# A change to a kernel

A Trainium2 kernel in raw Bass for eight cores. Each change is traced through the code before it is run; then its result is given, and at the end why.

## The inputs

From the reference program:

~~~python
kernel_name = 'mk_dlrm_tower_d1_rec_r8_9814b5'
~~~

The reference program's inputs, by name, type and shape, before any split over the cores:

~~~text
dense_ctx: float32 [2048, 16]
ids: int32 [2048, 40]
tbl_0: float32 [12500, 32]
tbl_1: float32 [1250, 32]
tbl_2: float32 [1000, 32]
tbl_3: float32 [12500, 32]
tbl_4: float32 [125000, 32]
tbl_5: float32 [125000, 32]
tbl_6: float32 [1000, 32]
tbl_7: float32 [125000, 32]
tbl_8: float32 [1250, 32]
tbl_9: float32 [1000, 32]
tbl_10: float32 [12500, 32]
tbl_11: float32 [1250, 32]
tbl_12: float32 [125000, 32]
tbl_13: float32 [12500, 32]
tbl_14: float32 [1250, 32]
tbl_15: float32 [1000, 32]
tbl_16: float32 [12500, 32]
tbl_17: float32 [12500, 32]
tbl_18: float32 [125000, 32]
tbl_19: float32 [12500, 32]
tbl_20: float32 [125000, 32]
tbl_21: float32 [1000, 32]
tbl_22: float32 [1000, 32]
tbl_23: float32 [1000, 32]
tbl_24: float32 [12500, 32]
tbl_25: float32 [12500, 32]
tbl_26: float32 [12500, 32]
tbl_27: float32 [1250, 32]
tbl_28: float32 [1000, 32]
tbl_29: float32 [1000, 32]
tbl_30: float32 [1000, 32]
tbl_31: float32 [12500, 32]
tbl_32: float32 [1000, 32]
tbl_33: float32 [1250, 32]
tbl_34: float32 [12500, 32]
tbl_35: float32 [1000, 32]
tbl_36: float32 [1000, 32]
tbl_37: float32 [1250, 32]
tbl_38: float32 [1000, 32]
tbl_39: float32 [12500, 32]
W_top1: float32 [796, 512]
b_top1: float32 [512]
W_top2: float32 [512, 256]
b_top2: float32 [256]
W_top3: float32 [256, 1]
L0_rec_W: float32 [780, 32, 32]
~~~

## The kernel

This version passes the check below. Lines that stand in the diff are not repeated here, as marked.

~~~python
# ... lines 1 to 3 stand in the diff
from concourse import mybir
from concourse.alu_op_type import AluOpType as ALU
F32 = mybir.dt.float32
I32 = mybir.dt.int32
ACT = mybir.ActivationFunctionType
CORES = 8
P = 128
FIELDS = 40
DIM = 32
PER = P // DIM
GROUPS = FIELDS // PER
BATCH = 2048
ROWS = BATCH // CORES
BT = ROWS // P
DENSE = 16
H1, H2 = 512, 256
M1, M2 = H1 // P, H2 // P
KIND = "HHGHGHGGGG"
HOT_AT = [n for n in range(GROUPS) if KIND[n] == "H"]
COLD_AT = [n for n in range(GROUPS) if KIND[n] == "G"]
HOT_GROUPS = len(HOT_AT)
SMALL = (2, 6, 9, 15, 21, 22, 23, 28, 29, 30, 32, 35, 36, 38, 1, 8, 11, 14, 27, 33)[:PER * HOT_GROUPS]
SMALL_ROWS = (1000,) * 14 + (1250,) * 6
HOT = len(SMALL)
GROUP_ROWS = [max(SMALL_ROWS[PER * g:PER * (g + 1)]) for g in range(HOT_GROUPS)]
LOW_BITS = [3 if rows <= 8 * P else 4 for rows in GROUP_ROWS]
LOW = [1 << bits for bits in LOW_BITS]
HIGH = [-(-rows // low) for rows, low in zip(GROUP_ROWS, LOW)]
PARTS = [low * DIM // P for low in LOW]
TABLE_COLS = [PER * low * DIM for low in LOW]
TABLE_AT = [sum(TABLE_COLS[:g]) for g in range(HOT_GROUPS + 1)]
COLD = tuple(f for f in range(FIELDS) if f not in SMALL)
ORDER = [0] * FIELDS
for _i, _n in enumerate(HOT_AT):
# ... lines 38 to 58 stand in the diff
UNITS = len(UNIT_LIST)
TWO_BLOCKS = 2 * P // (TILES * PER)
LAST = UNITS // TWO_BLOCKS * TWO_BLOCKS
ZBLOCKS = 2 * (UNITS // TWO_BLOCKS) + 1
SELS = P // (4 * PER)
assert UNITS - LAST == 2
def z_place(u, j):
    if u >= LAST:
        return ZBLOCKS - 1, DIM * j + PER * (u - LAST)
    r = u % TWO_BLOCKS
    return 2 * (u // TWO_BLOCKS) + j % 2, DIM * (2 * (r % 2) + j // 2) + PER * (r // 2)
FIRST_COL = []
_cols = 0
for _u in UNIT_LIST:
    if _u[0] == "quad":
        FIRST_COL.append(_cols if _u[2] == 0 else FIRST_COL[-1])
        _cols += 2 * P if _u[2] == 1 else 0
    else:
        FIRST_COL.append(_cols)
        _cols += TILES * P
W_COLS = _cols
PIECES = 3
def end_col(u):
    return FIRST_COL[u] + (2 if UNIT_LIST[u][0] == "quad" else TILES) * P
def tile_pairs(u):
    unit, out = UNIT_LIST[u], []
    for j in range(TILES):
        i, k = divmod(j, 2)
        if unit[0] == "quad":
            n, h = unit[1][k]
            q = 2 * unit[2] + i
            out.append((FIRST_COL[u] + P * k, [(q, PER * n + q, h, range(PER))]))
        elif unit[0] == "half":
# ... lines 92 to 99 stand in the diff
    if unit[0] == "quad":
        return max(n for n, _ in unit[1])
    return unit[1][0] if unit[0] == "half" else unit[1] + 1
PIECE_ENDS = []
for _p in range(PIECES):
    _want = W_COLS * (_p + 1) // PIECES
    PIECE_ENDS.append(min((end_col(u) for u in range(UNITS) if end_col(u) >= _want), default=W_COLS))
PIECE_ENDS[-1] = W_COLS
PIECE_OF = [min(p for p in range(PIECES) if PIECE_ENDS[p] >= end_col(u)) for u in range(UNITS)]
T_RING = 3
# ... lines 110 to 188 stand in the diff
DRAINS = [x for x in ORDERED if x[0] in ("drain_hot", "drain_units")]
DRAIN_OF = {}
for _i, _x in enumerate(DRAINS):
    if _x[0] == "drain_hot":
        DRAIN_OF[PRODUCT_OF["hot", _x[2], _x[3]]] = _i
    else:
        DRAIN_OF[PRODUCT_OF["unit", _x[1]]] = DRAIN_OF[PRODUCT_OF["unit", _x[1] + 1]] = _i
DRAIN_OF_UNITS = {x[1]: i for i, x in enumerate(DRAINS) if x[0] == "drain_units"}
DRAIN_NUMBER = {x[1:]: i for i, x in enumerate(DRAINS)}
ZOUTS = [x[1] for x in ORDERED if x[0] == "zout"]
# ... lines 199 to 204 stand in the diff
        def sb(name, shape, dt=F32):
            return ctx.enter_context(nc.sbuf_tensor(name, shape, dt))
        def ps(name, shape):
            return ctx.enter_context(nc.psum_tensor(name, shape, F32))
        def sem(name):
            return ctx.enter_context(nc.semaphore(name))
        idx = sb("idx", [P, BT, FIELDS], I32)
        low = sb("low", [P, HOT_GROUPS, PER * ROWS], I32)
        high = sb("high", [P, PER * ROWS], I32)
        one_hots = sb("one_hots", [P, 2, PER, ROWS])
        consts_sb = sb("consts_sb", [P, CONSTS])
        table = sb("table", [P, TABLE_AT[-1]])
        gathered = sb("gathered", [P, len(COLD_AT), BT, P])
        emb = sb("emb", [P, GROUPS, ROWS])
        w_sb = sb("w_sb", [P, W_COLS])
        prod = sb("prod", [P, PROD_RING, TILES, ROWS])
        z = sb("z", [P, ZBLOCKS, ROWS])
        dense_sb = sb("dense_sb", [DENSE, ROWS + H1])
        dense, w1_dense = dense_sb[:, 0:ROWS], dense_sb[:, ROWS:]
        middle_sb = sb("middle_sb", [P, len(LATE), ROWS])
        w1_sb = sb("w1_sb", [P, ZBLOCKS, H1])
        w2_sb = sb("w2_sb", [P, M1, H2])
        h1 = sb("h1", [P, M1, ROWS])
        h2 = sb("h2", [P, M2, ROWS])
        y = sb("y_sb", [1, ROWS])
        blank = sb("blank", [P, ROWS])
        blank2 = sb("blank2", [P, 1])
        pause = sb("pause", [P, PAUSE])
        ident = consts_sb[:, IDENT:IDENT + P]
        sel = consts_sb[:, SEL:SEL + SELS * DIM].rearrange("p (r m) -> p r m", r=SELS)
        fold = consts_sb[:, FOLD:FOLD + DIM]
        row_number = consts_sb[:, ROW:ROW + 1]
        low_number = consts_sb[:, LOWS:LOWS + max(PARTS)]
        b1_sb = consts_sb[:, B1:B1 + M1]
        b2_sb = consts_sb[:, B2:B2 + M2]
        w3_sb = consts_sb[:, W3:W3 + M2]
        t_ps = ps("t_ps", [P, T_RING, TILES, ROWS])
        h1_ps = ps("h1_ps", [P, M1 - len(LATE), ROWS])
        z_ps = ps("z_ps", [P, 2, ROWS])
        idx_loaded = sem("idx_loaded")
        hot_loaded = [sem(f"hot_loaded{g}") for g in range(HOT_GROUPS)]
        consts_loaded = sem("consts_loaded")
        table_loaded = [sem(f"table_loaded{g}") for g in range(HOT_GROUPS)]
        dense_loaded = sem("dense_loaded")
        w_loaded = [sem(f"w_loaded{p}") for p in range(PIECES)]
        w1_loaded = sem("w1_loaded")
        w2_loaded = sem("w2_loaded")
        gather_done = [sem(f"gather_done{i}") for i in range(len(COLD_AT))]
        paused = sem("paused")
        blank_ready = sem("blank_ready")
        low_ready = sem("low_ready")
        high_ready = sem("high_ready")
        hot_ready = sem("hot_ready")
        t_ready = sem("t_ready")
        p_ready = sem("p_ready")
        drained = sem("drained")
        turned = sem("turned")
        emb_ready = sem("emb_ready")
        z_out = sem("z_out")
        middle_ready = sem("middle_ready")
        middle_out = sem("middle_out")
        h1_ready = sem("h1_ready")
        late_ready = sem("late_ready")
        b1_ready = sem("b1_ready")
        a1_ready = sem("a1_ready")
        h2_ready = sem("h2_ready")
        a2_ready = sem("a2_ready")
        y_ready = sem("y_ready")
        y_copied = sem("y_copied")
        y_stored = sem("y_stored")
        block = ctx.enter_context(nc.Block())
        @block.sync
        def _(sp):
            def load_hot(g):
                own = slice(TABLE_AT[g], TABLE_AT[g + 1])
                sp.dma_start(low[:, g, :], hot_ids[g:g + 1, :].broadcast_to([P, PER * ROWS])).then_inc(hot_loaded[g], 16)
                if g == 0:
                    sp.dma_start(consts_sb[:, :], consts).then_inc(consts_loaded, 16)
                sp.dma_start(table[0:HIGH[g], own], hot_tables[0:HIGH[g], own]).then_inc(table_loaded[g], 16)
            def load_weights(p):
                first = PIECE_ENDS[p - 1] if p else 0
                sp.dma_start(w_sb[:, first:PIECE_ENDS[p]], weights[:, first:PIECE_ENDS[p]]).then_inc(w_loaded[p], 16)
            sp.dma_start(idx[:, :, :], ids).then_inc(idx_loaded, 16)
            load_hot(0)
            load_hot(1)
            load_weights(0)
            for g in range(2, HOT_GROUPS):
                load_hot(g)
            load_weights(1)
            sp.dma_start(dense_sb[:, :], dense_w).then_inc(dense_loaded, 16)
            sp.dma_start(w1_sb[:, :, :], w1).then_inc(w1_loaded, 16)
            load_weights(2)
            sp.dma_start(w2_sb[:, :, :], w2).then_inc(w2_loaded, 16)
        @block.gpsimd
        def _(pool):
            pool.wait_ge(idx_loaded, 16)
            for i, n in enumerate(COLD_AT):
                for q in range(PER):
                    k = PER * n + q
                    for t in range(BT):
                        nc.gpsimd.indirect_dma_start(
                            gathered[:, i, t, DIM * q:DIM * (q + 1)], None, tables[ORDER[k]],
                            bass.IndirectOffsetOnAxis(ap=idx[:, t, k:k + 1], axis=0),
                        ).then_inc(gather_done[i], 16)
                        before = BT * (PER * i + q) + t
                        if before:
                            pool.wait_ge(paused, before)
                        nc.gpsimd.memset(pause[:, :], 0.0).then_inc(paused, 1)
        @block.tensor
        def _(pe):
            def warm():
                pe.wait_ge(blank_ready, 1)
                for _ in range(WARM):
                    nc.tensor.matmul(z_ps[:, 0, :], blank[:, 0:P], blank[:, :], start=True, stop=True)
            def slot_free(s):
                if s < T_RING:
                    return
                what = SLOTS[s - T_RING]
                if what[0] == "turn":
                    pe.wait_ge(emb_ready, what[1] + 1)
                elif what[0] == "middle":
                    pe.wait_ge(middle_out, 1)
                else:
                    pe.wait_ge(p_ready, PRODUCT_OF[what] + 1)
            def fill_hot(s):
                _, g, part = SLOTS[s]
                slot_free(s)
                if part == 0:
                    pe.wait_ge(table_loaded[g], 16)
                    pe.wait_ge(hot_ready, g + 1)
                for q in range(PER):
                    col = TABLE_AT[g] + LOW[g] * DIM * q + P * part
                    last = nc.tensor.matmul(t_ps[:, s % T_RING, q, :], table[0:HIGH[g], col:col + P],
                                            one_hots[0:HIGH[g], g % 2, q, :], start=True, stop=True)
                last.then_inc(t_ready, 1)
            def drain_hot(s, g, part):
                i = PRODUCT_OF["hot", g, part]
                if part == 0:
                    slot_free(s)
                if (g, part) == (0, 0):
                    pe.wait_ge(consts_loaded, 16)
                pe.wait_ge(p_ready, i + 1)
                for q in range(PER):
                    last = nc.tensor.matmul(t_ps[DIM * q:DIM * (q + 1), s % T_RING, 0, :], fold,
                                            prod[:, i % PROD_RING, q, :], start=(part == 0), stop=(part == PARTS[g] - 1))
                last.then_inc(drained, 1)
            def turn(s, n):
                i = COLD_AT.index(n)
                slot_free(s)
                pe.wait_ge(gather_done[i], 16 * PER * BT)
                for t in range(BT):
                    last = nc.tensor.transpose(t_ps[:, s % T_RING, 0, P * t:P * (t + 1)], gathered[:, i, t, :], ident)
                last.then_inc(turned, 1)
# ... lines 358 to 391 stand in the diff
                    pe.wait_ge(z_out, u // TWO_BLOCKS)
                pe.wait_ge(p_ready, i[1] + 1)
                if u < LAST:
                    r = u % TWO_BLOCKS // 2
                    for c in range(4):
                        last = nc.tensor.matmul(z_ps[DIM * c:DIM * (c + 1), :, :], sel[:, r, :],
                                                prod[:, i[c // 2] % PROD_RING, 2 * (c % 2):2 * (c % 2) + 2, :],
                                                start=(r == 0), stop=(r == SELS - 1))
                else:
                    for r in range(2):
                        for j in range(TILES):
# ... lines 403 to 455 stand in the diff
                    last = nc.tensor.matmul(t_ps[0:1, s3 % T_RING, 0, :], w3_sb[:, k:k + 1], h2[:, k, :],
                                            start=(k == 0), stop=(k == M2 - 1))
                last.then_inc(y_ready, 1)
            for step, *a in ORDERED:
                if step == "warm":
                    warm()
                elif step == "fill_hot":
                    fill_hot(*a)
                elif step == "drain_hot":
# ... lines 465 to 482 stand in the diff
        def _(act):
            def emb_out(s, n):
                done = nc.scalar.copy(emb[:, n, :], t_ps[:, s % T_RING, 0, :])
                if KIND[n] == "H":
                    done._wait_ge(drained, DRAIN_NUMBER[s, HOT_AT.index(n), PARTS[HOT_AT.index(n)] - 1] + 1)
                else:
                    done._wait_ge(turned, COLD_AT.index(n) + 1)
                done.then_inc(emb_ready, 1)
            def zout(blocks):
                u = TWO_BLOCKS * (blocks[0] // 2 + 1) - 2 if len(blocks) == 2 else LAST
                n = len(blocks)
# ... lines 494 to 507 stand in the diff
                                                bias=b2_sb[:, m:m + 1])
                    done._wait_ge(h2_ready, m + 1)
                    done.then_inc(a2_ready, 1)
                done = nc.scalar.copy(y[0:1, :], t_ps[0:1, s3 % T_RING, 0, :])
                done._wait_ge(y_ready, 1)
                done.then_inc(y_copied, 1)
                act.wait_ge(y_copied, 1)
                act.dma_start(out, y[0:1, :]).then_inc(y_stored, 16)
            act.wait_ge(blank_ready, 1)
            nc.scalar.activation(blank2[:, :], blank[:, 0:1], ACT.Relu)
            act.wait_ge(consts_loaded, 16)
            for step, *a in ORDERED:
                if step == "out":
# ... lines 521 to 528 stand in the diff
        @block.vector
        def _(dve):
            def one_hot(g):
                if g >= 1:
                    dve.wait_ge(hot_ready, g)
                dve.wait_ge(hot_loaded[g], 16)
                nc.vector.tensor_scalar(high[:, :], low[:, g, :], LOW_BITS[g], None,
                                        ALU.logical_shift_right).then_inc(high_ready, 1)
                dve.wait_ge(high_ready, g + 1)
                nc.vector.tensor_scalar(low[:, g, :], low[:, g, :], LOW[g] - 1, None,
                                        ALU.bitwise_and).then_inc(low_ready, 1)
                if g == 0:
                    dve.wait_ge(consts_loaded, 16)
                if g >= 2:
                    dve.wait_ge(t_ready, PRODUCT_OF["hot", g - 2, PARTS[g - 2] - 1] + 1)
                nc.vector.tensor_scalar(one_hots[0:HIGH[g], g % 2, :, :].rearrange("p q b -> p (q b)"),
                                        high[0:HIGH[g], :], row_number[0:HIGH[g]], None, ALU.is_equal).then_inc(hot_ready, 1)
            def product(i):
                what, s = PRODUCTS[i], PRODUCT_SLOT[i]
                if what[0] == "hot":
                    done = product_hot(i, s, *what[1:])
                else:
                    done = product_unit(i, s, what[1])
                done._wait_ge(t_ready, i + 1)
                done.then_inc(p_ready, 1)
            def product_hot(i, s, g, part):
                if part == 0:
                    dve.wait_ge(low_ready, g + 1)
                return nc.vector.scalar_tensor_tensor(prod[:, i % PROD_RING, :, :].rearrange("p q b -> p (q b)"), low[:, g, :],
                                                      low_number[:, part:part + 1],
                                                      t_ps[:, s % T_RING, :, :].rearrange("p q b -> p (q b)"),
                                                      ALU.is_equal, ALU.mult)
            def product_unit(i, s, u):
                unit = UNIT_LIST[u]
                result, first = (x.rearrange("p (i k) b -> p i k b", i=2) for x in
                                 (prod[:, i % PROD_RING, :, :], t_ps[:, s % T_RING, :, :]))
                if unit[0] == "quad":
                    h, g = (x[1] for x in unit[1])
                    second = emb[:, h:g + 1:max(g - h, 1), :].unsqueeze(1)
# ... lines 568 to 580 stand in the diff
                if step == "one_hot":
# ... lines 582 to 594 stand in the diff
ROW = FOLD + DIM
LOWS = ROW + 1
B1 = LOWS + max(PARTS)
B2 = B1 + M1
W3 = B2 + M2
CONSTS = W3 + M2 + 3
def pair_number(i, j):
    return i * FIELDS - i * (i + 1) // 2 + (j - i - 1)
def pair_of(first, second):
    return pair_number(min(first, second), max(first, second)), first > second
def build(shapes):
    nc = bass.Bass("TRN2", target_bir_lowering=False)
    aps = {k: nc.dram_tensor(k, shape, mybir.dt.from_np(dtype), kind="ExternalInput").ap()
           for k, (shape, dtype) in shapes.items()}
    out = nc.dram_tensor("y", (1, ROWS), F32, kind="ExternalOutput").ap()
    tower(nc, aps["ids"], aps["hot_ids"], aps["consts"], aps["hot_tables"], aps["dense_w"],
          {f: aps[f"tbl_{f}"] for f in COLD}, aps["weights"], aps["w1"], aps["w2"], out)
    return nc
def kernel(**inputs):
    from concourse.bass_utils import run_bass_kernel_spmd
    a = {k: np.asarray(v) for k, v in inputs.items()}
    pairs = a["L0_rec_W"]
    turned = pairs.transpose(0, 2, 1)
    weights = np.zeros((PER, DIM, W_COLS // DIM, DIM), np.float32)
    w1 = np.zeros((P, ZBLOCKS, H1), np.float32)
    for u in range(UNITS):
        for j, (col, fields) in enumerate(tile_pairs(u)):
            block, row = z_place(u, j)
            for q, field, h, places in fields:
                for p in places:
                    k, is_turned = pair_of(ORDER[field], ORDER[PER * h + p])
                    weights[q, :, col // DIM + p, :] = turned[k] if is_turned else pairs[k]
                    w1[row + p, block] = a["W_top1"][k]
    consts = np.zeros((P, CONSTS), np.float32)
    consts[np.arange(P), IDENT + np.arange(P)] = 1.0
    for r in range(SELS):
        for p in range(PER):
            consts[DIM * p:DIM * (p + 1), SEL + DIM * r + PER * r + p] = 1.0
    consts[np.arange(P), FOLD + np.arange(P) % DIM] = 1.0
    consts[:, ROW] = np.arange(P)
    for part in range(max(PARTS)):
        consts[:, LOWS + part] = P // DIM * part + np.arange(P) // DIM
    consts[:, B1:B1 + M1] = a["b_top1"].reshape(M1, P).T
    consts[:, B2:B2 + M2] = a["b_top2"].reshape(M2, P).T
    consts[:, W3:W3 + M2] = a["W_top3"].reshape(M2, P).T
    hot_tables = np.zeros((P, TABLE_AT[-1]), np.float32)
    for i, f in enumerate(SMALL):
        g, q = divmod(i, PER)
        rows = np.zeros((HIGH[g] * LOW[g], DIM), np.float32)
        rows[:SMALL_ROWS[i]] = a[f"tbl_{f}"]
        col = TABLE_AT[g] + LOW[g] * DIM * q
        hot_tables[:HIGH[g], col:col + LOW[g] * DIM] = rows.reshape(HIGH[g], LOW[g] * DIM)
    shared = {
        "weights": weights.reshape(P, W_COLS),
        "w1": w1,
        "consts": consts,
        "hot_tables": hot_tables,
        "w2": np.ascontiguousarray(a["W_top2"].reshape(M1, P, H2).transpose(1, 0, 2)),
    }
    for f in COLD:
        shared[f"tbl_{f}"] = np.ascontiguousarray(a[f"tbl_{f}"])
    ids = a["ids"][:, list(ORDER)].reshape(CORES, BT, P, FIELDS).transpose(0, 2, 1, 3)
    hot_ids = a["ids"][:, list(SMALL)].reshape(CORES, ROWS, HOT_GROUPS, PER).transpose(0, 2, 3, 1)
    hot_ids = hot_ids.reshape(CORES, HOT_GROUPS, PER * ROWS)
    dense_t = a["dense_ctx"].reshape(CORES, ROWS, DENSE).transpose(0, 2, 1)
    dense_w = [np.concatenate([dense_t[c], a["W_top1"][-DENSE:]], axis=1) for c in range(CORES)]
    maps = [{**shared, "ids": np.ascontiguousarray(ids[c]), "hot_ids": np.ascontiguousarray(hot_ids[c]),
             "dense_w": np.ascontiguousarray(dense_w[c])}
            for c in range(CORES)]
    nc = build({k: (v.shape, v.dtype) for k, v in maps[0].items()})
    r = run_bass_kernel_spmd(nc, maps, core_ids=list(range(CORES)))
    return np.concatenate([r.results[c]["y"].reshape(ROWS, 1) for c in range(CORES)])
~~~

## The check

Each version is built for the chip and then run in the instruction-level simulator with its race detector on. The run must end, and the outputs must be finite and agree with the reference within bounds. A version can fail by a data race, a semaphore race, a deadlock, NaN or inf, wrong values, a read of memory that it has not written, or a refusal by the build. The simulator fills memory that was never written with NaN and refuses most reads of bytes that still belong to an earlier tile.

## Change 1, to the kernel above

~~~diff
--- before.py
+++ after.py
@@ -1,3 +1,4 @@
+import math
 from contextlib import ExitStack
 import numpy as np
 import concourse.bass as bass
@@ -38,21 +39,23 @@
     ORDER[PER * _n:PER * (_n + 1)] = SMALL[PER * _i:PER * (_i + 1)]
 for _i, _n in enumerate(COLD_AT):
     ORDER[PER * _n:PER * (_n + 1)] = COLD[PER * _i:PER * (_i + 1)]
-DIAGONAL = (((0, (1, 2)), (2, (3,)), (3, (0,))), ((1, (2, 3)),))
+DIAGONAL = (((0, (1, 2)), (1, (3,))), ((2, (1, 3)), (3, (0,))))
 TILES = 4
 def all_units():
     halves = [(n, h) for n in range(GROUPS) for h in range(n)]
     at = [[] for _ in range(GROUPS)]
-    waiting = []
+    waiting, diagonals = [], []
     for n in range(GROUPS):
         waiting += [(m, h) for m, h in halves if m == n]
         while len(waiting) > 1:
             two = sorted((waiting.pop(0), waiting.pop(0)), key=lambda x: x[1])
             at[n] += [("quad", two, 0), ("quad", two, 1)]
         if n % 2:
-            at[n].append(("diagonal", n - 1))
-    for half in waiting:
-        at[GROUPS - 1].append(("half", half))
+            diagonals.append(("diagonal", n - 1))
+        if len(diagonals) == 2:
+            at[n] += diagonals
+            diagonals = []
+    at[GROUPS - 1] += diagonals + [("half", half) for half in waiting]
     return at
 UNITS_AT = all_units()
 UNIT_LIST = [u for us in UNITS_AT for u in us]
@@ -92,8 +95,8 @@
             n, h = unit[1]
             out.append((FIRST_COL[u] + P * j, [(j, PER * n + j, h, range(PER))]))
         else:
-            n = unit[1] + i
-            out.append((FIRST_COL[u] + P * j, [(q, PER * n + q, n, places) for q, places in DIAGONAL[k]]))
+            n = unit[1] + k
+            out.append((FIRST_COL[u] + P * j, [(q, PER * n + q, n, places) for q, places in DIAGONAL[i]]))
     return out
 def last_group(u):
     unit = UNIT_LIST[u]
@@ -110,79 +113,164 @@
 PROD_RING = 8
 WARM = 8
 PAUSE = 240
-LATE = (2, 3)
+EARLY, LATE = (0, 1), (2, 3)
 MIDDLE = 4
-LAYER2_ORDER = (0, 2, 1, 3)
+HOT_IDS_AT = (15, 38, 64, 77)
+TABLES_AT = (34, 42, 67, 93)
+WEIGHTS_AT = (77, 105, 128)
+LAYER1_AT = 130
+GATHER_AT, GATHER_STEP = 17, 27
+START = 17
+MATMUL_TO_OTHER, TO_MATMUL = 0.6, 0.45
+ONE_HOT, PRODUCT, COPY, COPY2 = 5.1, 2.7, 1.2, 1.6
+class Plan:
+    def __init__(self):
+        self.order = [("warm",)]
+        self.slots = []
+        self.free = [0.0] * T_RING
+        self.pe, self.dve, self.act = START, 0.0, 0.0
+        self.emb = []
+        self.one_hot = []
+        self.filled = [0] * HOT_GROUPS
+        self.folded = [0] * HOT_GROUPS
+        self.hot_product = {}
+        self.fold_slot = {}
+        self.unit = 0
+        self.undrained = []
+        self.z_at = {}
+        self.z_free = 0.0
+        self.middle_out = None
+        layer1 = [("middle", k, m) for k in ("dense", *range(MIDDLE)) for m in LATE]
+        layer1 += [("early", k, m) for k in ("dense", *range(ZBLOCKS - 1)) for m in EARLY]
+        layer1 += [("late", k, m) for k in ("middle", *range(MIDDLE, ZBLOCKS - 1)) for m in LATE]
+        layer1 += [(kind, ZBLOCKS - 1, m) for kind, ms in (("early", EARLY), ("late", LATE)) for m in ms]
+        self.layer1 = layer1
+    def slot(self, *what):
+        self.slots.append(what)
+        return len(self.slots) - 1
+    def slot_at(self, ahead=0):
+        return max(self.free[(len(self.slots) + i) % T_RING] for i in range(ahead + 1))
+    def one_hots_before(self, time):
+        while len(self.one_hot) < HOT_GROUPS:
+            g = len(self.one_hot)
+            if g >= 2 and self.filled[g - 2] < PARTS[g - 2]:
+                return
+            start = max(self.dve, HOT_IDS_AT[g])
+            if start + ONE_HOT > time:
+                return
+            self.dve = start + ONE_HOT
+            self.one_hot.append(self.dve)
+            self.order.append(("one_hot", g))
+    def product(self, s):
+        self.dve = max(self.dve, self.pe + MATMUL_TO_OTHER) + PRODUCT
+        self.free[s % T_RING] = self.dve
+        return self.dve
+    def copied(self, length):
+        self.act = max(self.act, self.pe + MATMUL_TO_OTHER) + length
+        return self.act
+    def could_start(self):
+        out = []
+        hot = next((g for g in range(HOT_GROUPS) if self.folded[g] < PARTS[g]), None)
+        n = len(self.emb)
+        if hot is not None and HOT_AT[hot] == n:
+            filled, folded = self.filled[hot], self.folded[hot]
+            if filled < PARTS[hot] and filled - folded < 2:
+                self.one_hots_before(math.inf)
+                out.append((max(self.slot_at(), TABLES_AT[hot], self.one_hot[hot]), 1, ("fill_hot", hot, filled)))
+            if filled > folded and (folded or filled > 1):
+                ready = self.hot_product[hot, folded]
+                out.append((ready if folded else max(ready, self.slot_at()), 1, ("drain_hot", hot, folded)))
+        elif n < GROUPS:
+            i = COLD_AT.index(n)
+            out.append((max(self.slot_at(), GATHER_AT + GATHER_STEP * (i + 1)), 1, ("turn", n)))
+        u = self.unit
+        if u < UNITS and max(last_group(u), last_group(u + 1)) < n and len(self.undrained) < 2:
+            out.append((max(self.slot_at(1), self.emb[last_group(u)], self.emb[last_group(u + 1)],
+                            WEIGHTS_AT[PIECE_OF[u + 1]]), 0, ("fill_two", u)))
+        if self.undrained:
+            u, ready = self.undrained[0]
+            out.append((ready if u % TWO_BLOCKS else max(ready, self.z_free), 2, ("drain_units", u)))
+        if self.layer1:
+            kind, k, m = self.layer1[0]
+            ready = LAYER1_AT if k == "dense" else self.slot_at() if k == "middle" else self.z_at.get(k)
+            if kind == "early" and k == "dense":
+                ready = max(ready, self.middle_out)
+            if ready is not None and (k != "middle" or u == UNITS):
+                out.append((max(ready, LAYER1_AT), 3, ("layer1", kind, k, m)))
+        return [(max(self.pe, ready + TO_MATMUL), rank, step) for ready, rank, step in out if ready < math.inf]
+    def choose(self):
+        steps = self.could_start()
+        if not steps:
+            return None
+        first = min(steps, key=lambda x: (round(2 * x[0]), x[1]))
+        others = [x for x in steps if x[1] < 3]
+        if first[1] == 3 and others and first[0] + 1 > min(x[0] for x in others) + 0.7:
+            first = min(others, key=lambda x: (round(2 * x[0]), x[1]))
+        return first
+    def take(self, start, step):
+        kind, *a = step
+        if kind == "fill_hot":
+            g, part = a
+            self.one_hots_before(start + 4)
+            s = self.slot("hot", g, part)
+            self.pe = start + 4
+            self.order.append(("fill_hot", s))
+            self.hot_product[g, part] = self.product(s)
+            self.filled[g] += 1
+        elif kind == "drain_hot":
+            g, part = a
+            if part == 0:
+                self.fold_slot[g] = self.slot("turn", HOT_AT[g])
+                self.free[self.fold_slot[g] % T_RING] = math.inf
+            s = self.fold_slot[g]
+            self.pe = start + 1
+            self.order.append(("drain_hot", s, g, part))
+            self.folded[g] += 1
+            if self.folded[g] == PARTS[g]:
+                self.free[s % T_RING] = self.copied(COPY)
+                self.emb.append(self.act)
+                self.order.append(("out", s, HOT_AT[g]))
+        elif kind == "turn":
+            s = self.slot("turn", a[0])
+            self.pe = start + 1.4
+            self.free[s % T_RING] = self.copied(COPY)
+            self.emb.append(self.act)
+            self.order += [("turn", s, a[0]), ("out", s, a[0])]
+        elif kind == "fill_two":
+            u = a[0]
+            length = 2 if UNIT_LIST[u][0] == "quad" else 4
+            self.one_hots_before(start + length)
+            self.pe = start + length
+            s = [self.slot("unit", u), self.slot("unit", u + 1)]
+            self.order.append(("fill_two", s, u))
+            self.product(s[0])
+            self.undrained.append((u, self.product(s[1])))
+            self.unit += 2
+        elif kind == "drain_units":
+            u = self.undrained.pop(0)[0]
+            self.pe = start + 2
+            self.order.append(("drain_units", u))
+            if (u + 2) % TWO_BLOCKS == 0 or u + 2 == UNITS:
+                blocks = sorted({z_place(u, j)[0] for j in range(TILES)})
+                self.order.append(("zout", blocks))
+                self.z_free = self.copied(COPY2)
+                self.z_at.update({k: self.z_free for k in blocks})
+        else:
+            self.layer1.pop(0)
+            self.pe = start + 1
+            if a[1:] == ["middle", LATE[0]]:
+                self.slot("late")
+            self.order.append(step)
+            if a == ["middle", MIDDLE - 1, LATE[-1]]:
+                self.order.append(("middle_out",))
+                self.middle_out = self.copied(COPY2)
 def steps():
-    order = [("warm",), ("one_hot", 0), ("one_hot", 1)]
-    slots = []
-    products = []
-    waiting = []
-    layer1 = []
-    def slot(*what):
-        slots.append(what)
-        if what[0] in ("hot", "unit"):
-            products.append(what)
-        return len(slots) - 1
-    def drain_two():
-        u = waiting.pop(0)
-        waiting.pop(0)
-        order.append(("drain_units", u))
-        if (u + 2) % TWO_BLOCKS == 0 or u + 2 == UNITS:
-            blocks = sorted({z_place(u, j)[0] for j in range(TILES)})
-            order.append(("zout", blocks))
-            layer1.extend([("rest",)] + [("layer1", k, m) for k in blocks for m in range(M1) if m not in LATE])
-    def piece_of_layer1():
-        if layer1:
-            order.append(layer1.pop(0))
-    unit = 0
-    for n in range(GROUPS):
-        if KIND[n] == "H":
-            g = HOT_AT.index(n)
-            while len(waiting) > 1:
-                drain_two()
-            order += [("fill_hot", slot("hot", g, 0)), ("fill_hot", slot("hot", g, 1))]
-            s = slot("turn", n)
-            for part in range(PARTS[g]):
-                order.append(("drain_hot", s, g, part))
-                if part + 2 < PARTS[g]:
-                    order.append(("fill_hot", slot("hot", g, part + 2)))
-            order.append(("out", s, n))
-            if g + 2 < HOT_GROUPS:
-                order.append(("one_hot", g + 2))
-        else:
-            if n == GROUPS - 1:
-                order.append(("middle", slot("middle")))
-            s = slot("turn", n)
-            order += [("turn", s, n), ("out", s, n)]
-        if n + 1 < GROUPS and KIND[n + 1] == "H" and n < 1:
-            continue
-        ready = [u for m in range(n + 1) for u in range(UNITS) if u >= unit and UNIT_LIST[u] in UNITS_AT[m]]
-        while ready:
-            if UNIT_LIST[ready[0]][0] == "quad":
-                two = [ready.pop(0), ready.pop(0)]
-                order.append(("fill_two", [slot("unit", u) for u in two], two))
-            else:
-                two = [ready.pop(0)]
-                order.append(("fill_one", slot("unit", two[0]), two[0]))
-            unit += len(two)
-            while len(waiting) > 1:
-                drain_two()
-            piece_of_layer1()
-            piece_of_layer1()
-            waiting.extend(two)
-    while len(waiting) > 1:
-        drain_two()
-    last_ones = [x for x in layer1 if x != ("rest",)]
-    early = [x for x in last_ones if x[1] < ZBLOCKS - 1]
-    order[-2:-2] = early
-    order += last_ones[len(early):]
-    late = slot("late")
-    before_last = next(i for i, x in enumerate(order) if x == ("zout", [ZBLOCKS - 1])) - 1
-    order[before_last:before_last] = [("late_layer1", late, k, m) for k in range(MIDDLE, ZBLOCKS - 1) for m in LATE]
-    order += [("late_layer1", late, ZBLOCKS - 1, m) for m in LATE]
-    order.append(("layers23", slot("layer2"), slot("layer3")))
-    return order, slots, products
+    plan = Plan()
+    while (step := plan.choose()) is not None:
+        plan.take(step[0], step[2])
+    assert plan.unit == UNITS and not plan.undrained and not plan.layer1
+    plan.order.append(("layers23", plan.slot("layer2"), plan.slot("layer3")))
+    return plan.order, plan.slots, [what for what in plan.slots if what[0] in ("hot", "unit")]
 ORDERED, SLOTS, PRODUCTS = steps()
 PRODUCT_OF = {what: i for i, what in enumerate(PRODUCTS)}
 PRODUCT_SLOT = [SLOTS.index(what) for what in PRODUCTS]
@@ -199,6 +287,9 @@
 ZOUT_OF = {k: i for i, ks in enumerate(ZOUTS) for k in ks}
 assert [x[2] for x in ORDERED if x[0] == "out"] == list(range(GROUPS))
 FIRST_OF_GROUP = [u for u in range(UNITS) if last_group(u) > max([last_group(v) for v in range(u)], default=-1)]
+LATE_SLOT = SLOTS.index(("late",))
+_layer1 = [x[1:] for x in ORDERED if x[0] == "layer1" and x[2] not in ("dense", "middle")]
+FIRST_OF_Z = [x for i, x in enumerate(_layer1) if ZOUT_OF[x[1]] not in [ZOUT_OF[y[1]] for y in _layer1[:i]]]
 FIRST_OF_PIECE = [u for u in range(UNITS) if PIECE_OF[u] not in [PIECE_OF[v] for v in range(u)]]
 def tower(nc, ids, hot_ids, consts, hot_tables, dense_w, tables, weights, w1, w2, out):
     with ExitStack() as ctx:
@@ -358,34 +449,37 @@
             def tile(s, u, j):
                 col, fields = tile_pairs(u)[j]
                 q, f = fields[0][:2]
-                rows = slice(DIM * q, DIM * (q + 1)) if UNIT_LIST[u][0] == "quad" else slice(0, P)
-                return nc.tensor.matmul(t_ps[:, s % T_RING, j, :], w_sb[rows, col:col + P],
-                                        emb[rows, f // PER, :], start=True, stop=True)
+                rows = slice(DIM * q, DIM * (q + 1))
+                if UNIT_LIST[u][0] != "quad":
+                    rows = slice(P // 2 * (q // 2), P // 2 * (q // 2 + 1))
+                return nc.tensor.matmul(t_ps[:, s % T_RING, j, :], w_sb[rows, col:col + P], emb[rows, f // PER, :],
+                                        start=True, stop=True)
             def unit_ready(u):
                 if u in FIRST_OF_PIECE:
                     pe.wait_ge(w_loaded[PIECE_OF[u]], 16)
                 if u in FIRST_OF_GROUP:
                     pe.wait_ge(emb_ready, last_group(u) + 1)
-            def fill_one(s, u):
+            def fill_two(s, u):
                 unit_ready(u)
-                slot_free(s)
-                for j in range(TILES):
-                    last = tile(s, u, j)
-                last.then_inc(t_ready, 1)
-            def fill_two(s, u):
-                unit_ready(u[0])
-                unit_ready(u[1])
-                if s[0] >= T_RING and not SLOTS[s[0] - T_RING][0] == SLOTS[s[1] - T_RING][0] == "unit":
+                unit_ready(u + 1)
+                if s[0] >= T_RING and not {SLOTS[i - T_RING][0] for i in s} <= {"unit", "hot"}:
                     slot_free(s[0])
                 slot_free(s[1])
-                tile(s[0], u[0], 0)
-                tile(s[0], u[0], 2)
-                tile(s[1], u[1], 0)
-                tile(s[1], u[1], 2)
-                tile(s[0], u[0], 1)
-                tile(s[0], u[0], 3).then_inc(t_ready, 1)
-                tile(s[1], u[1], 1)
-                tile(s[1], u[1], 3).then_inc(t_ready, 1)
+                if UNIT_LIST[u][0] == "quad":
+                    tile(s[0], u, 0)
+                    tile(s[0], u, 2)
+                    tile(s[1], u + 1, 0)
+                    tile(s[1], u + 1, 2)
+                    tile(s[0], u, 1)
+                    tile(s[0], u, 3).then_inc(t_ready, 1)
+                    tile(s[1], u + 1, 1)
+                    tile(s[1], u + 1, 3).then_inc(t_ready, 1)
+                else:
+                    for i in range(2):
+                        tile(s[i], u + i, 0)
+                        tile(s[i], u + i, 2)
+                        tile(s[i], u + i, 1)
+                        tile(s[i], u + i, 3).then_inc(t_ready, 1)
             def drain_units(u):
                 i = PRODUCT_OF["unit", u], PRODUCT_OF["unit", u + 1]
                 if u % TWO_BLOCKS == 0 and u:
@@ -403,53 +497,45 @@
                             last = nc.tensor.matmul(z_ps[DIM * j:DIM * (j + 1), 0, :], sel[:, r, :],
                                                     prod[:, i[r] % PROD_RING, j, :], start=(r == 0), stop=(r == 1))
                 last.then_inc(drained, 1)
-            def layer1(k, m):
-                if m == 0:
-                    pe.wait_ge(z_out, ZOUT_OF[k] + 1)
-                if (k, m) == (0, 0):
+            def layer1(kind, k, m):
+                i = m % len(LATE)
+                into = t_ps[:, LATE_SLOT % T_RING, i, :] if kind == "late" else h1_ps[:, i, :]
+                if (kind, k, i) == ("middle", "dense", 0):
                     pe.wait_ge(w1_loaded, 16)
                     pe.wait_ge(dense_loaded, 16)
-                    for i in range(M1 - len(LATE)):
-                        nc.tensor.matmul(h1_ps[:, i, :], w1_dense[:, P * i:P * (i + 1)], dense,
-                                         start=(i == 0), stop=False, skip_group_check=True)
-                last = nc.tensor.matmul(h1_ps[:, m, :], w1_sb[:, k, P * m:P * (m + 1)], z[:, k, :],
-                                        start=False, stop=(k == ZBLOCKS - 1), skip_group_check=True)
-                if k == ZBLOCKS - 1 and m == M1 - len(LATE) - 1:
-                    last.then_inc(h1_ready, 1)
-            def middle(s):
-                slot_free(s)
-                for i, m in enumerate(LATE):
-                    nc.tensor.matmul(t_ps[:, s % T_RING, i, :], w1_dense[:, P * m:P * (m + 1)], dense,
-                                     start=(i == 0), stop=False, skip_group_check=True)
-                for k in range(MIDDLE):
-                    for i, m in enumerate(LATE):
-                        last = nc.tensor.matmul(t_ps[:, s % T_RING, i, :], w1_sb[:, k, P * m:P * (m + 1)], z[:, k, :],
-                                                start=False, stop=(k == MIDDLE - 1), skip_group_check=True)
-                last.then_inc(middle_ready, 1)
-            def late_layer1(s, k, m):
-                i = LATE.index(m)
-                if (k, i) == (MIDDLE, 0):
-                    slot_free(s)
-                    for j in range(len(LATE)):
-                        nc.tensor.matmul(t_ps[:, s % T_RING, j, :], ident, middle_sb[:, j, :],
-                                         start=(j == 0), stop=False, skip_group_check=True)
-                last = nc.tensor.matmul(t_ps[:, s % T_RING, i, :], w1_sb[:, k, P * m:P * (m + 1)], z[:, k, :],
-                                        start=False, stop=(k == ZBLOCKS - 1), skip_group_check=True)
-                if (k, m) == (ZBLOCKS - 1, LATE[-1]):
-                    last.then_inc(late_ready, 1)
+                if (kind, k, i) == ("early", "dense", 0):
+                    pe.wait_ge(middle_out, 1)
+                if (k, i) == ("middle", 0):
+                    slot_free(LATE_SLOT)
+                if k == "dense":
+                    pair = w1_dense[:, P * m:P * (m + 1)], dense
+                elif k == "middle":
+                    pair = ident, middle_sb[:, i, :]
+                else:
+                    pair = w1_sb[:, k, P * m:P * (m + 1)], z[:, k, :]
+                    if (kind, k, m) in FIRST_OF_Z:
+                        pe.wait_ge(z_out, ZOUT_OF[k] + 1)
+                done = nc.tensor.matmul(into, *pair, start=(k in ("dense", "middle") and i == 0),
+                                        stop=(k == (MIDDLE if kind == "middle" else ZBLOCKS) - 1), skip_group_check=True)
+                if (kind, k, m) == ("middle", MIDDLE - 1, LATE[-1]):
+                    done.then_inc(middle_ready, 1)
+                elif (kind, k) == ("early", ZBLOCKS - 1):
+                    done.then_inc(h1_ready, 1)
+                elif (kind, k) == ("late", ZBLOCKS - 1):
+                    done.then_inc(late_ready, 1)
             def layers23(s2, s3):
                 pe.wait_ge(w2_loaded, 16)
                 slot_free(s2)
                 slot_free(s3)
-                for k in LAYER2_ORDER:
+                for k in range(M1):
                     if k in LATE:
                         pe.wait_ge(b1_ready, LATE.index(k) + 1)
                     else:
                         pe.wait_ge(a1_ready, k + 1)
                     for m in range(M2):
                         last = nc.tensor.matmul(t_ps[:, s2 % T_RING, 2 * m, :], w2_sb[:, k, P * m:P * (m + 1)], h1[:, k, :],
-                                                start=(k == LAYER2_ORDER[0]), stop=(k == LAYER2_ORDER[-1]))
-                        if k == LAYER2_ORDER[-1]:
+                                                start=(k == 0), stop=(k == M1 - 1))
+                        if k == M1 - 1:
                             last.then_inc(h2_ready, 1)
                 for k in range(M2):
                     pe.wait_ge(a2_ready, k + 1)
@@ -465,18 +551,12 @@
                     drain_hot(*a)
                 elif step == "turn":
                     turn(*a)
-                elif step == "fill_one":
-                    fill_one(*a)
                 elif step == "fill_two":
                     fill_two(*a)
                 elif step == "drain_units":
                     drain_units(*a)
                 elif step == "layer1":
                     layer1(*a)
-                elif step == "middle":
-                    middle(*a)
-                elif step == "late_layer1":
-                    late_layer1(*a)
                 elif step == "layers23":
                     layers23(*a)
         @block.scalar
@@ -494,14 +574,14 @@
                 done = nc.scalar.copy(z[:, blocks[0]:blocks[0] + n, :], z_ps[:, 0:n, :])
                 done._wait_ge(drained, DRAIN_OF_UNITS[u] + 1)
                 done.then_inc(z_out, 1)
-            def middle(s):
-                done = nc.scalar.copy(middle_sb[:, :, :], t_ps[:, s % T_RING, 0:len(LATE), :])
+            def middle():
+                done = nc.scalar.copy(middle_sb[:, :, :], h1_ps[:, :, :])
                 done._wait_ge(middle_ready, 1)
                 done.then_inc(middle_out, 1)
             def layers123(s2, s3):
-                for m in range(M1 - len(LATE)):
+                for m in EARLY:
                     done = nc.scalar.activation(h1[:, m, :], h1_ps[:, m, :], ACT.Relu, bias=b1_sb[:, m:m + 1])
-                    done._wait_ge(h1_ready, 1)
+                    done._wait_ge(h1_ready, m + 1)
                     done.then_inc(a1_ready, 1)
                 for m in range(M2):
                     done = nc.scalar.activation(h2[:, m, :], t_ps[:, s2 % T_RING, 2 * m, :], ACT.Relu,
@@ -521,8 +601,8 @@
                     emb_out(*a)
                 elif step == "zout":
                     zout(*a)
-                elif step == "middle":
-                    middle(*a)
+                elif step == "middle_out":
+                    middle()
                 elif step == "layers23":
                     layers123(*a)
             act.wait_ge(y_stored, 16)
@@ -568,13 +648,13 @@
                 elif unit[0] == "half":
                     second = emb[:, unit[1][1]:unit[1][1] + 1, :].unsqueeze(1)
                 else:
-                    second = emb[:, unit[1]:unit[1] + 2, :].unsqueeze(2)
+                    second = emb[:, unit[1]:unit[1] + 2, :].unsqueeze(1)
                 return nc.vector.tensor_tensor(result, first, second.broadcast_to([P, 2, 2, ROWS]), ALU.mult)
             def layer1_out(s):
                 for i, m in enumerate(LATE):
                     done = nc.vector.tensor_scalar(h1[:, m, :], t_ps[:, s % T_RING, i, :], b1_sb[:, m:m + 1], 0.0,
                                                    ALU.add, ALU.max)
-                    done._wait_ge(late_ready, 1)
+                    done._wait_ge(late_ready, i + 1)
                     done.then_inc(b1_ready, 1)
             nc.vector.memset(blank[:, :], 0.0).then_inc(blank_ready, 1)
             for step, *a in ORDERED:
@@ -582,13 +662,11 @@
                     one_hot(*a)
                 elif step == "fill_hot":
                     product(PRODUCT_OF[SLOTS[a[0]]])
-                elif step == "fill_one":
-                    product(PRODUCT_OF[SLOTS[a[0]]])
                 elif step == "fill_two":
                     for s in a[0]:
                         product(PRODUCT_OF[SLOTS[s]])
                 elif step == "layers23":
-                    layer1_out(SLOTS.index(("late",)))
+                    layer1_out(LATE_SLOT)
 IDENT = 0
 SEL = IDENT + P
 FOLD = SEL + SELS * DIM
~~~

### Trace

1. Hunks in order, without judgement.
 - `import math`.
 - `DIAGONAL` and `all_units` regroup the diagonal units in pairs; this alters `UNIT_LIST`, `w_sb` columns and z rows.
 - `tile_pairs` swaps i and k for diagonals.
 - `EARLY`, the timing constants and `Plan` replace `steps()`; slots of `t_ps`, DVE order and Act order change.
 - `LATE_SLOT` and `FIRST_OF_Z` are added.
 - `tile` uses 64 rows for non-quad units; `fill_two` takes them too and `fill_one` goes.
 - `layer1` merges three functions; `h1_ps` now also holds the middle sums; `h1_ready` and `late_ready` are raised twice.
 - `layers23` uses natural order over `range(M1)`.
 - Act: `middle` copies from `h1_ps`; activation m waits `h1_ready` m+1.
 - DVE: the diagonal `second` uses `unsqueeze(1)`; `layer1_out` waits `late_ready` i+1.

2. Unit counts. There are 45 halves: 22 quad pairs make 44 units and one half remains. Five diagonals bring `UNITS` to 50. `TWO_BLOCKS` is 256/16 = 16, `LAST` is 48, and `ZBLOCKS` is 7. at[2] has 2 units, at[3] has 4 quads and diagonals 0 and 2, and at[4] has 4. Every list has even length. Units 48 and 49 are diagonal 8 and the half. Thus `fill_two(u)` with u, u+1 never splits a quad pair. The `assert UNITS - LAST == 2` closes it.

3. Diagonal values. Entry 0 gives pairs 01, 02, 13; entry 1 gives 21, 23, 30. All six pairs appear once. Tile j = 2i + k has group `unit[1] + k`, and `second = emb[:, unit[1]:unit[1] + 2, :].unsqueeze(1)` varies with k. For i=0 the nonzero weight rows are q 0 and 1 (partitions 0-63); for i=1 they are 64-127. `slice(P // 2 * (q // 2), ...)` selects exactly these. For the half, tile j has q=j, so rows 0-63 serve j 0,1 and 64-127 serve j 2,3. Values close.

4. Do two row tiles write one bank together? `t_ps` takes 4 KiB per slot, two banks: tiles 0,1 in the first, 2,3 in the second. In order 0, 2, 1, 3, the first bank gets only row tile 0 and the second only row tile 64. No such collision arises. Matmuls complete in program order, so the increment on tile 3 also covers tile 1.

5. Planner by hand. `PARTS` is 2, 2, 2, 4. One-hots 0 and 1 come first, then fill (0,0) at 34.45 and (0,1) at 38.45, with fold slot 2. One-hot 2 precedes fill (1,0). Its wait is `t_ready` 2, already issued by PE. One-hot 3 precedes fill (2,0) and waits `t_ready` 4, also from earlier fills. No cycle is found.

6. Could a pair of units take the two slots after group 3's fold slot, leaving the planner stuck? Fill (3,0) goes in slot 13 at 95.75, units 2,3 in slots 14,15 at 99.75, fill (3,1) in slot 16 at 103.5, and drain (3,0) opens fold slot 17 at 107.5. Next, fill (3,2) can start at 108.9 in slot 18; `fill_two` 4 needs slot 19 too, free at 111.15, hence 111.6. The hot fill wins. After that `slot_at(1)` is infinite for units, and fill (3,3) takes slot 19. The fold finishes.

7. Ring of 8 products. No printed DVE wait guards `prod`, so PE order must. Units undrained at a fill are under two pairs and `filled - folded < 2` for hot, so at most six products are outstanding. In the tightest stretch, units 2,3 are products 9,10, and hot (3,3) is product 13; product 17 is still far off. DVE waits `t_ready` i+1, which follows the older drains in PE's order. This closes for the traced stretch.

8. Slot reuse. `fill_two` skips `slot_free(s[0])` only if both old slots are "unit" or "hot"; `p_ready` for the later product covers the earlier. A turn slot forces both waits. The end is unit 48, unit 49, late, layer2, layer3 with a ring of 3, so "late" is never looked up in `PRODUCT_OF`.

9. Middle sums. `h1_ps` is 2×256 fp32, one 2 KiB bank. Start is set only for dense i=0, so i=1 overwrites cleared bits. Act copies after `middle_ready`, and early dense waits `middle_out`. z reads: (middle,0,2), (middle,2,2), (early,4,0), (early,6,0) wait `z_out` 1, 2, 3, 4. These close.

10. The two-step increments. The last layer-1 entries are (early,6,0), (early,6,1), (late,6,2), (late,6,3). `elif (kind, k) == ("early", ZBLOCKS - 1): done.then_inc(h1_ready, 1)` fires after m=0, giving value 1, before m=1 has completed. Act then runs `activation(h1[:, 0, :], h1_ps[:, 0, :], ...)` on `_wait_ge(h1_ready, 0 + 1)`. Is the PE finished with that bank? (early,6,1) is writing `h1_ps[:, 1, :]`, bytes 1024-2047 of the same bank, on all partitions. No wait stands between the two matmuls or between that write and the Act read. By the Trainium skill's PSUM page, TensorE writing and ScalarE reading one bank and quadrant at once collide even at disjoint columns.

11. The same on DVE. `late_ready` 1 follows (late,6,2), written at tile 0 of the late slot; `layer1_out` reads tile 0 while (late,6,3) writes tile 1. Tiles 0 and 1 share the slot's first bank. A second conflict arises. Layer 2 differs: `t_ps[:, s2 % T_RING, 2 * m, :]` puts m 0 and 1 in separate banks, so its per-m `h2_ready` is safe. The old code raised `h1_ready` and `late_ready` only after both columns were done.

12. Weighing. Units, planner, ring and middle sums close where traced. The `h1_ready` split comes first: the next matmul is queued directly behind the incrementing one, so Act's read is unordered with a PE write to the same bank, and overlap is nearly unavoidable. `late_ready` repeats it. The forecast is a PSUM bank conflict.

Verdict before the run: it fails with a data race (chance of passing: 12 in 100).

### Result

The version failed with a data race.

~~~text
PsumBankConflict: PSUM bank conflict (core 0): Activation READ(h1_ps) and the earlier PE WRITE(h1_ps) both use PSUM bank 6, partitions 0-31, and nothing orders them: the earlier instruction is PE instruction #436 and engine Activation is only synchronized with PE instructions through #435.
Prior Instruction I-815 :  PE Matmult out=[dt.float32@h1_ps_set+256:[[512, 128], [1, 256]]] in=[dt.float32@z_set+1536:[[1792, 128], [1, 256]], dt.float32@w1_sb_set+3200:[[3584, 128], [1, 128]]] start_tensor_calc=False stop_tensor_calc=True tile_size=(128, 128) tile_position=(0, 0)  update:S[h1_ready]++1
Current Instruction I-857 : ACT Activation wait:S[h1_ready]>=1 out=[dt.float32@h1_set:[[1024, 128], [1, 256]]] in=[dt.float32@h1_ps_set:[[512, 128], [1, 256]], dt.float32@consts_sb_set+421:[[432, 128], [1, 1]], 1, 0] func=ActivationFunctionType.Relu  update:S[a1_ready]++1
~~~

## Trying a fix

Step 10 found this fault: I-815, PE #436, is (early,6,1) writing `h1_ps` column 256, while I-857 waits for `h1_ready` 1, given by #435. Step 11 names its twin on `late_ready`. Each semaphore should rise once, after its bank's last write.

~~~diff
--- before.py
+++ after.py
@@ -520,7 +520,7 @@
                 if (kind, k, m) == ("middle", MIDDLE - 1, LATE[-1]):
                     done.then_inc(middle_ready, 1)
-                elif (kind, k) == ("early", ZBLOCKS - 1):
+                elif (kind, k, m) == ("early", ZBLOCKS - 1, EARLY[-1]):
                     done.then_inc(h1_ready, 1)
-                elif (kind, k) == ("late", ZBLOCKS - 1):
+                elif (kind, k, m) == ("late", ZBLOCKS - 1, LATE[-1]):
                     done.then_inc(late_ready, 1)
             def layers23(s2, s3):
@@ -582,5 +582,5 @@
                 for m in EARLY:
                     done = nc.scalar.activation(h1[:, m, :], h1_ps[:, m, :], ACT.Relu, bias=b1_sb[:, m:m + 1])
-                    done._wait_ge(h1_ready, m + 1)
+                    done._wait_ge(h1_ready, 1)
                     done.then_inc(a1_ready, 1)
                 for m in range(M2):
@@ -655,5 +655,5 @@
                     done = nc.vector.tensor_scalar(h1[:, m, :], t_ps[:, s % T_RING, i, :], b1_sb[:, m:m + 1], 0.0,
                                                    ALU.add, ALU.max)
-                    done._wait_ge(late_ready, i + 1)
+                    done._wait_ge(late_ready, 1)
                     done.then_inc(b1_ready, 1)
             nc.vector.memset(blank[:, :], 0.0).then_inc(blank_ready, 1)
~~~

The increments now sit on (early,6,1) and (late,6,3), the last writes to their banks, so both readers start after them. Each semaphore ends at 1 and every wait on it asks for 1, so no count is missing. Layer 2 keeps its two increments because its columns lie in separate banks. What remains is a fault in the planner's order, such as reuse of `prod`, that the first report hid; the printed lines show none. Chance of passing: 90 in 100.

The patched version passed the check.

The run confirms that the four lines together close the reported conflict and that no further fault shows; the patched version was not run on a chip. The patch cures the fault. It gives up part of the change, the per-column increments, and with them the overlap of each reader's first column with the last matmul. The `late_ready` pair was not run alone, so only the bank rule supports it. The printed lines show no further place.

## Why change 1 failed

The deciding rule is in the message and in the Trainium skill's PSUM page: two engines may not use one bank and quadrant at once, whatever the columns. Before change 1, `h1_ready` rose only at `m == M1 - len(LATE) - 1` of the last block, after both writes.

A chip is exposed as well: overlap raises `PSUM_COLLISION` and mostly returns wrong data to the reader. Whether the two overlap in time there was not run.

The trace in hindsight. Step 10 decided it, and it holds: the message names exactly the pair that it describes.

Step 11's second fault, on `late_ready`, was real by the same rule but unreported; the patched version removes it in the same run. Step 12's "nearly unavoidable" is a guess about timing. Step 7's "under two pairs" is tested only before a fill of units, by `len(self.undrained) < 2`, so the code does not promise it at a hot fill. Its bound of six outstanding products also does not show that the oldest lies fewer than eight products back. The step traced only one stretch of the `prod` ring; the patched version's pass settles that doubt, and the doubt over a deadlock from the planner's order, for the simulator.

To carry over. When a completion increment is split so that a reader may start after each column, work out whether the remaining matmuls write the PSUM bank and quadrant that the reader uses. If they do, the read and those matmuls must be ordered: the reader waits for the last of them, as in the patch, or the next matmul waits for the read. Otherwise the columns need separate banks or quadrants.
